# A change to a kernel

A Trainium2 kernel in raw Bass. Each change is traced through the code before it is run; then its result is given, and at the end why.

## The inputs

From the reference program:

~~~python
kernel_name = 'mk_decoder_preln_d1_seqx_r4_8a4c88'
~~~

The reference program's inputs, by name, type and shape:

~~~text
x: float32 [4, 1024, 256]
ctx_1024: float32 [4, 154, 256]
L0_attn_W_in: float32 [256, 1024]
L0_attn_conv_w: float32 [512, 4]
L0_attn_conv_b: float32 [512]
L0_attn_W_x: float32 [512, 32]
L0_attn_W_dt: float32 [512, 512]
L0_attn_b_dt: float32 [512]
L0_attn_A_log: float32 [512, 16]
L0_attn_D: float32 [512]
L0_attn_W_out: float32 [512, 256]
L0_xattn_hW: float32 [256, 256]
L0_xattn_hb: float32 [256]
L0_xattn_cW: float32 [256, 256]
L0_xattn_cb: float32 [256]
L0_xattn_qW: float32 [256, 256]
L0_xattn_qb: float32 [256]
L0_xattn_kW: float32 [256, 256]
L0_xattn_kb: float32 [256]
L0_xattn_vW: float32 [256, 256]
L0_xattn_vb: float32 [256]
L0_xattn_oW: float32 [256, 256]
L0_xattn_ob: float32 [256]
L0_ffn_norm_weight: float32 [256]
L0_ffn_gate_weight: bfloat16 [8, 256]
L0_ffn_gate_bias: bfloat16 [8]
L0_ffn_mlp1_weight: bfloat16 [8, 512, 256]
L0_ffn_mlp1_bias: bfloat16 [8, 512]
L0_ffn_mlp2_weight: bfloat16 [8, 256, 256]
L0_ffn_mlp2_bias: bfloat16 [8, 256]
~~~

## The kernel

This version passes the check below. Parts that the changes do not touch are left out, as marked.

~~~python
from contextlib import ExitStack
import concourse.bass as bass
from concourse import mybir
F32 = mybir.dt.float32
BF16 = mybir.dt.bfloat16
U32 = mybir.dt.uint32
ACT = mybir.ActivationFunctionType
ALU = mybir.AluOpType
AX_X = mybir.AxisListType.X
P = 128
HALF = 512
EPS = 1e-5
LIMIT = 7.0
ALPHA = 1.702
STEP_CAP = 30.0
def decoder_layer(nc, t, out):
    B, S, D = t["x"].shape
    DI = t["W_dt"].shape[0]
    N = t["A_log"].shape[1]
    KTAPS = t["conv_w"].shape[1]
    PAD = KTAPS - 1
    E = t["gate_wT"].shape[1]
    I = t["mlp2_wT"].shape[1]
    LK = t["ctxT"].shape[1] // B
    DK, CT, TT = D // P, DI // P, S // P
    NH = S // HALF
    TH = TT // NH
    KEYS = LK // 2
    ALLK = B * LK
    assert NH == 2 and DK == 2 and I == 2 * P and LK % 2 == 0 and KEYS <= P and E * NH == N
    bd = nc.dram_tensor("b_rows", (B * N, S), F32, kind="Internal").ap()
# ... lines 32 to 38 left out
    with ExitStack() as ctx:
        def sb(name, shape, dt=F32):
            return ctx.enter_context(nc.sbuf_tensor(name, shape, dt))
        def sem(name):
            return ctx.enter_context(nc.semaphore(name))
# ... lines 44 to 46 left out
        w_x = sb("w_x", [P, CT, 2 * N])
        conv_w = sb("conv_w_sb", [P, CT, KTAPS])
        chan = sb("chan", [P, 3, CT])
        a_neg = sb("a_neg", [P, CT * N])
        w1 = sb("w1", [P, E * DK * 2 * I], BF16)
        w2 = sb("w2", [P, E * 2 * D])
        bias1 = sb("bias1", [P, E * 4])
        bias2 = sb("bias2", [64, D])
# ... lines 55 to 59 left out
        w_qo = sb("w_qo", [P, DK, D])
        rows = sb("rows", [64, S])
        ident = sb("ident", [P, P])
        ident16 = sb("ident16", [P, P], BF16)
        ones = bias2[0:1, 0:P]
# ... lines 65 to 70 left out
        xc = sb("xc", [P, CT, S])
        dt = sb("dt", [P, CT, S])
        dtu = sb("dtu", [P, CT, S])
        b_bc = sb("b_bc", [P, NH, HALF])
        c_tok = sb("c_tok", [P, TT, N])
# ... lines 76 to 78 left out
        work = sb("work", [P, 10240])
        wbc = sb("wbc", [P, 2, HALF])
        res = sb("res", [P, TH, D])
# ... lines 82 to 89 left out
        h = work[:, 0:4096].rearrange("p (c d t) -> p c d t", c=2, d=CT)
        dbu = work[:, 4096:6144].rearrange("p (r t) -> p r t", r=4)
        ex_g = work[:, 6144:7168].rearrange("p (j t) -> p j t", j=2)
        ex_t = work[:, 7168:8192].rearrange("p (j t) -> p j t", j=2)
# ... lines 94 to 103 stand in the diff
        nf = work[:, 5120:6144].bitcast(BF16).rearrange("p (a d) -> p a d", a=TT)
        o = [6144]
        def small(*shape):
            n = 1
            for extent in shape:
# ... lines 109 to 113 left out
        lg16 = small(TT, E // 2).bitcast(BF16)
        lg, m8, i8f, comb = (small(TT, E) for _ in range(4))
        i8 = small(TT, 8).bitcast(U32)
        tw = small(4, TT)
        tden = small(1, TT)[:, 0, :]
        eq = small(2, TT, E)
        o = [0]
# ... lines 121 to 127 stand in the diff
        vT = ctxT
        fbias = part(4 * DK).rearrange("p (n k) -> p n k", n=4)
        bq = part(DK).rearrange("p (k n) -> p k n", n=1)
        o_row = part(D)
        ob_row = part(D)[0:1, :]
        a_log = part(CT * N)
# ... lines 134 to 145 stand in the diff
        w_fold = sem("w_fold")
        w_late = sem("w_late")
        passed = sem("passed")
        consts = sem("consts")
        shift_set = sem("shift_set")
        act_scaled = sem("act_scaled")
        dve_scaled = sem("dve_scaled")
        fold_ready = sem("fold_ready")
        fold_kept = sem("fold_kept")
        fold_stored = sem("fold_stored")
# ... lines 156 to 159 left out
        b_stored = sem("b_stored")
# ... lines 161 to 170 left out
        act_freed = sem("act_freed")
        dve_freed = sem("dve_freed")
        conv_done = sem("conv_done")
# ... lines 174 to 179 stand in the diff
        dbu_ready = sem("dbu_ready")
        scan_done = sem("scan_done")
        hT_ready = sem("hT_ready")
# ... lines 183 to 185 left out
        l_ready = sem("l_ready")
        t_ready = sem("t_ready")
        neg_ready = sem("neg_ready")
        lin_ready = sem("lin_ready")
        u_ready = sem("u_ready")
        a_ready = sem("a_ready")
        aw_ready = sem("aw_ready")
        p2_ready = sem("p2_ready")
# ... lines 194 to 207 left out
        halves = range(NH)
        jobs_a = ([("T", k, c) for c in halves for k in range(DK)] +
                  [("X", d, c) for d in range(CT) for c in halves] +
                  [("B", 0, c) for c in halves] + [("C", 0, 0)] +
                  [("S", d, c) for d in range(CT) for c in halves])
        jobs_c = ([("Z", d, c) for d in range(CT) for c in halves] +
                  [("Y", d, c) for d in range(CT) for c in halves] +
                  [("O", a, 0) for a in range(TT)] +
                  [("T2", k, c) for c in halves for k in range(DK)] +
                  [("Q", a, 0) for a in range(TT)] +
                  [("PT", k, c) for c in halves for k in range(2)] +
# ... lines 219 to 224 stand in the diff
        index, freed = {}, {}
        for i, job in enumerate(jobs_a + jobs_c):
            mine = job[0] in by_act
            n_freed[mine] += 1
            index[job], freed[job] = i + 1, (mine, n_freed[mine])
        def wait_apart(eng, sem, value):
            eng.wait_ge(sem, value)
            eng.sem_inc(passed, 1)
        def wait_mm(eng, b, job):
            eng.wait_ge(mm_ready, b * n_jobs + index[job])
        def wait_freed(eng, b, job):
            mine, n = freed[job]
            eng.wait_ge(act_freed if mine else dve_freed, b * n_freed[mine] + n)
        def bank_of(job):
            jobs = jobs_a if job in jobs_a else jobs_c
            return ps[:, jobs.index(job) % 8, :]
        FOLD_LOADS = 6 + 1 + 1 + 4
        fold_jobs = ([("WQH", k, 0) for k in range(DK)] + [("c", k, c) for k in range(DK) for c in range(2)] +
                     [("k", k, c) for k in range(DK) for c in range(2)] +
                     [("v", k, c) for k in range(DK) for c in range(2)] +
                     [("KQ", k, c) for k in range(DK) for c in range(2)] +
                     [("KROW", 0, c) for c in range(2)] + [("WQO", k, 0) for k in range(DK)] +
# ... lines 247 to 252 stand in the diff
        def unit(b, hf, it, par, c):
            return b * units_row + hf * (units_row // 2) + it * 4 + par * 2 + c
        def state(b, hf, it, par):
            return b * N + hf * (N // 2) + it * 2 + par
        ITS = N // 4
        DBU_CREDIT, SCAN_CREDIT, HT_CREDIT, AW_CREDIT, A_CREDIT, P2_CREDIT = 8, 4, 2, 4, 2, 4
# ... lines 259 to 279 left out
        def _(sp):
# ... lines 281 to 305 left out
            sp.dma_start(vod.rearrange("(b p) f -> p b f", p=KEYS),
                         vo_all.rearrange("p (b f) -> p b f", b=B)).then_inc(fold_stored, 16)
            sp.dma_start(k_rowd.rearrange("b (o f) -> o b f", o=1), k_row.rearrange("o (b f) -> o b f", b=B)
                         ).then_inc(fold_stored, 16)
            sp.wait_ge(fold_stored, 3 * 16)
            def phase_a(b):
# ... lines 312 to 315 left out
                sp.dma_start(kq[:, :, :], kqd[bass.ds(b * P, P), :].rearrange("p (k f) -> p k f", k=DK)
                             ).then_inc(kv_loaded, 16)
                sp.dma_start(vo[:, :, :], vod[bass.ds(b * KEYS, KEYS), :].rearrange("p (k f) -> p k f", k=2)
# ... lines 319 to 325 stand in the diff
                    wait_apart(sp, out_stored, (bp * 2 + hf) * 16 + STORE_CREDIT)
                    sp.dma_start(res[:, :, :],
                                 x2d[bass.ds(bp * S + hf * HALF, HALF), :].rearrange("(a p) d -> p a d", p=P)
                                 ).then_inc(res_loaded, 16)
                def store_out(hf):
                    wait_apart(sp, out_ready, bp * 2 + hf + 1)
                    sp.dma_start(out_rows[bass.ds(bp * S + hf * HALF, HALF), :].rearrange("(a p) d -> p a d", p=P),
                                 res[:, :, :]).then_inc(out_stored, 16)
# ... lines 334 to 367 left out
        def _(pool):
# ... lines 369 to 373 left out
            pool.memset(ones, 1.0).then_inc(consts, 1)
            pool.memset(minus_half[:, :], -0.5).then_inc(consts, 1)
            pool.iota(iota[:, 0, :], [[1, E]], base=0, channel_multiplier=0,
                      allow_small_or_imprecise_dtypes=True).then_inc(consts, 1)
            pool.wait_ge(consts, 1)
            pool.affine_select(out=ident[:, :], in_=ident[:, :], compare_op=ALU.not_equal, fill=1.0, base=0,
                               pattern=[[-1, P]], channel_multiplier=1).then_inc(consts, 1)
            pool.wait_ge(consts, 5)
            pool.tensor_copy(ident16[:, :], ident[:, :]).then_inc(consts, 1)
            def norm_scale(n):
                pool.wait_ge(ve_ready, n + 1)
                pool.tensor_tensor(rstd[:, :], ve[:, :], minus_half[:, :], ALU.pow).then_inc(rstd_ready, 1)
# ... lines 386 to 393 stand in the diff
                                           ALU.mult).then_inc(dtu_ready, 1)
            def loop(b, bp):
                def weigh(hf, it, par, c):
# ... lines 397 to 403 stand in the diff
                def body(hf, it, par, c, first):
                    if b is not None:
                        pool.wait_ge(b_loaded[c], state(b, hf, it, par) * 16 + 16)
                        pool.wait_ge(dtu_ready, b * CT * NH + CT * NH)
                        for d in range(CT):
                            pool.wait_ge(scan_done, unit(b, hf, it, par, c) * CT + d + 1)
                            pool.tensor_tensor(dbu[:, d, :], dtu[:, d, c * HALF:(c + 1) * HALF],
                                               b_bc[:, c, :], ALU.mult).then_inc(dbu_ready, 1)
# ... lines 412 to 421 left out
            def phase_c(b):
                for d in range(CT):
                    for c in halves:
                        wait_freed(pool, b, ("Y", d, c))
                        cols = slice(c * HALF, (c + 1) * HALF)
# ... lines 427 to 433 left out
        def _(act):
            act.sem_inc(g_ready, 1)
            act.sem_inc(l_ready, 1)
            for dst, name in ((qwT, "qWT"), (cwT, "cWT"), (kwT, "kWT"), (vwT, "vWT"), (owT, "oWT")):
                act.dma_start(dst, t[name].rearrange("(k p) f -> p k f", p=P)).then_inc(w_fold, 16)
            act.dma_start(hwb[:, :, 0:D], t["hW"].rearrange("(k p) f -> p k f", p=P)).then_inc(w_fold, 16)
            act.dma_start(hwb[:, :, D:D + 1], t["hb"].rearrange("(k p o) -> p k o", p=P, o=1),
                          allow_slow_non_contiguous=True).then_inc(w_fold, 16)
            act.dma_start(ctxT, t["ctxT"].rearrange("(k p) f -> p k f", p=P)).then_inc(w_fold, 16)
            for i, name in enumerate(("qb", "cb", "kb", "vb")):
                act.dma_start(fbias[:, i, :], t[name].rearrange("(k p) -> p k", p=P),
                              allow_slow_non_contiguous=True).then_inc(w_fold, 16)
            act.dma_start(ob_row, t["ob"].rearrange("(a f) -> a f", a=1)).then_inc(w_fold, 16)
            act.wait_ge(w_early, 9 * 16)
            act.activation(a_neg[:, :], a_log, ACT.Exp).then_inc(act_scaled, 1)
# ... lines 449 to 478 stand in the diff
                    wait_mm(act, b, job)
                    act.activation(xnT[:, k, c * HALF:(c + 1) * HALF], bank_of(job), ACT.Copy
                                   ).then_inc(act_freed, 1)
                def conv_in(d):
                    for c in halves:
                        wait_mm(act, b, ("X", d, c))
                        act.activation(xp[:, d % 2, PAD + c * HALF:PAD + (c + 1) * HALF],
# ... lines 486 to 507 stand in the diff
                    act.wait_ge(shift_set, 3)
                    act.wait_ge(dve_scaled, 5)
                def body(hf, it, par, c):
                    def decay(d):
                        wait_apart(act, scan_done, unit(b, hf, it, par, c) * CT + d + 3)
                        act.activation(ps[:, d % 2, :], dt[:, d, c * HALF:(c + 1) * HALF], ACT.Exp,
                                       scale=a_neg[:, bass.ds(it * 2 + (d * N + hf * (N // 2) + par), 1)]
                                       ).then_inc(exp_ready, 1)
                    def gate_in():
                        wait_apart(act, a_ready, s - 1 + A_CREDIT)
                        wait_apart(act, p1_ready, s * 2 + 1)
                        act.activation(ex_g[:, c, :], ps[:, 4, :], ACT.Relu, scale=-1.0,
                                       bias=bias1[:, bass.ds(col, 1)]).then_inc(g_ready, 1)
                    def linear_in():
                        wait_apart(act, aw_ready, s - 1 + AW_CREDIT)
                        wait_apart(act, p1_ready, s * 2 + 2)
                        act.activation(ex_l[:, c, :], ps[:, 5, :], ACT.Relu, scale=-1.0,
                                       bias=bias1[:, bass.ds(col + 2, 1)]).then_inc(l_ready, 1)
                    def gate_tanh_():
                        wait_apart(act, g_ready, s + 2)
                        act.activation(ex_t[:, c, :], ex_g[:, c, :], ACT.Tanh, scale=-ALPHA / 2,
                                       bias=shift[:, 1:2]).then_inc(t_ready, 1)
                    def negated():
                        wait_apart(act, t_ready, s + 1)
                        act.activation(ex_g[:, c, :], ex_g[:, c, :], ACT.Identity, bias=shift[:, 0:1]
                                       ).then_inc(neg_ready, 1)
                    def linear():
                        wait_apart(act, l_ready, s + 2)
                        act.activation(ex_l[:, c, :], ex_l[:, c, :], ACT.Relu, scale=-1.0,
                                       bias=shift[:, 2:3]).then_inc(lin_ready, 1)
                    if bp is not None:
# ... lines 539 to 549 stand in the diff
                            for c in halves:
                                body(hf, it, par, c)
            def phase_c(b):
                for i, (_, d, c) in enumerate(jobs_c[0:8]):
# ... lines 554 to 562 left out
                for a in range(TT):
                    act.wait_ge(negm_ready, b * TT + a + 1)
                    act.activation(probs[:, a, :], bank_of(("Q", a, 0))[:, 0:LK], ACT.Exp, scale=float(D) ** -0.5,
                                   bias=negm[:, a:a + 1], accum_out=rsum[:, a:a + 1]).then_inc(act_freed, 1)
# ... lines 567 to 589 left out
        def _(dve):
# ... lines 591 to 603 left out
            def norm(b, n, dst, done):
# ... lines 605 to 612 left out
                dve.tensor_scalar(ve[:, :], mv[:, :, 1], EPS, None, ALU.add).then_inc(ve_ready, 1)
                dve.wait_ge(rstd_ready, b * 4 + n + 1)
                for a in range(TT):
                    dve.tensor_scalar(dst[:, a, 0:D], xt[:, a, :], mv[:, a, 0:1], rstd[:, a:a + 1],
                                      ALU.subtract, ALU.mult).then_inc(done, 1)
            def phase_a(b):
                links[0] = 0
                norm(b, 0, xn, xn_ready)
                if isinstance(b, int):
# ... lines 622 to 642 stand in the diff
                        dve.wait_ge(conv_done, base + k)
                        dve.scalar_tensor_tensor(v, xp[:, d % 2, k:k + S], conv_w[:, d, k:k + 1], v,
# ... lines 645 to 679 stand in the diff
                    ta = (1 - c) * TH + a
                    n = it * 2 + (hf * (N // 2) + par - (1 if c == 0 else 0))
                    dve.wait_ge(hT_ready, u * TH + a + 1)
                    dve.scalar_tensor_tensor(stage[:, ta, :], ps[:, 2 + a % 2, :], c_tok[:, ta, bass.ds(n, 1)],
                                             stage[:, ta, :], ALU.mult, ALU.add).then_inc(hT_used, 1)
                def finalize(hf):
                    dve.wait_ge(p2_ready, unit(bp, hf, ITS - 1, 1, 1) + 1 + P2_CREDIT)
                    dve.tensor_copy(mix[:, 0:HALF], ps[:, 6, :])
                    dve.tensor_copy(mix[:, HALF:2 * HALF], ps[:, 7, :]).then_inc(mix_taken, 1)
                    dve.wait_ge(mix_taken, bp * 2 + hf + 2)
                    flat16 = xc16[:, hf * TH:(hf + 1) * TH, :].rearrange("p a d -> p (a d)")
                    dve.tensor_tensor(mix[:, :], mix[:, :], flat16, ALU.add).then_inc(mix_added, 1)
# ... lines 692 to 694 left out
                    dve.tensor_tensor(flat, mix[:, :], flat, ALU.add).then_inc(out_ready, 1)
                    wait_apart(dve, out_ready, bp * 2 + hf + 1)
                def body(hf, it, par, c, first):
                    if b is not None:
                        u = unit(b, hf, it, par, c)
                    if bp is not None:
                        s = unit(bp, hf, it, par, c)
                    for d in range(CT):
                        if b is not None:
                            dve.wait_ge(exp_ready, u * CT + d + 1)
                            dve.wait_ge(dbu_ready, u * CT + d + 1 + DBU_CREDIT)
                            start = 0.0 if c == 0 else h[:, 0, d, HALF - 1:HALF]
# ... lines 707 to 712 stand in the diff
                        if b is not None and not (hf == 0 and first):
                            accumulate(hf, it, par, c, d)
# ... lines 715 to 723 stand in the diff
                    for a in range(TH):
                        accumulate(1, ITS, 0, 0, a)
                if bp is not None:
                    finalize(1)
            def phase_c(b):
                for job in jobs_c[0:8]:
                    _, d, c = job
                    cols = slice(c * HALF, (c + 1) * HALF)
                    dve.wait_ge(gate_tanh, b * CT * NH + d * NH + c + 1)
                    dve.scalar_tensor_tensor(dt[:, d, cols], dt[:, d, cols], 1.0, bank_of(job),
                                             ALU.add, ALU.mult).then_inc(dve_freed, 1)
                for job in jobs_c[8:16]:
                    _, d, c = job
                    cols = slice(c * HALF, (c + 1) * HALF)
# ... lines 738 to 792 left out
                for n in range(2):
                    ins = dve.tensor_tensor(eq[:, n, :, :], eq[:, n, :, :],
                                            tw[:, 2 + n, :].rearrange("p (a o) -> p a o", o=1).broadcast_to([P, TT, E]),
                                            ALU.mult)
                link(b, ins)
                dve.tensor_tensor(comb[:, :, :], eq[:, 0, :, :], eq[:, 1, :, :], ALU.add).then_inc(comb_ready, 1)
                if isinstance(b, int):
                    per_row[0] = links[0]
            over_rows(dve, phase_a, loop, phase_c)
# ... lines 802 to 833 stand in the diff
                return mm
            def free_bank(b, jobs, job):
                i = jobs.index(job)
                if i >= 8:
                    wait_freed(pe, b, jobs[i - 8])
            def transposes(b, job, src, idn, n_norm):
                _, k, c = job
                bank = bank_of(job)
                for a in range(TH):
                    mm = pe.transpose(bank[:, a * P:(a + 1) * P], src[:, c * TH + a, k * P:(k + 1) * P], idn[:, :])
                return mm
            def phase_a(b):
                if not isinstance(b, int):
# ... lines 847 to 853 stand in the diff
                        transposes(b, ("T", k, c), xn, ident, 0).then_inc(mm_ready, 1)
                if isinstance(b, int):
                    pe.wait_ge(w_early, 9 * 16)
                for d in range(CT):
                    for c in halves:
                        job = ("X", d, c)
                        free_bank(b, jobs_a, job)
# ... lines 861 to 877 stand in the diff
                        job = ("S", d, c)
                        free_bank(b, jobs_a, job)
                        product(bank_of(job), [(w_dt[:, k, d * P:(d + 1) * P], xc[:, k, c * HALF:(c + 1) * HALF])
                                               for k in range(CT)]).then_inc(mm_ready, 1)
                wait_freed(pe, b, ("B", 0, NH - 1))
                wait_freed(pe, b, ("S", CT - 1, NH - 1))
            def loop(b, bp):
                if bp is not None:
                    wait_freed(pe, bp, ("CT", 0, NH - 1))
                    pe.wait_ge(dve_scaled, 5)
                def transpose_states(u, c, tiles):
                    for a in tiles:
                        pe.wait_ge(hT_used, u * TH + a + 1)
                        for d in range(CT):
                            mm = pe.transpose(ps[:, 2 + a % 2, d * P:(d + 1) * P],
# ... lines 893 to 900 left out
                def down_product(s, c, col):
                    pe.wait_ge(aw_ready, s + 1 + AW_CREDIT)
                    for a in range(TH):
                        mm = pe.matmul(ps[:, 6 + a // 2, (a % 2) * D:(a % 2 + 1) * D],
                                       ex_a[:, c, a * P:(a + 1) * P], w2[:, bass.ds(col, D)],
                                       start=False, stop=True, skip_group_check=True)
                    mm.then_inc(p2_ready, 1)
                def body(hf, it, par, c, first):
                    if bp is not None:
                        s = unit(bp, hf, it, par, c)
                        wcol = (it * 2 + par) * (DK * 2 * I) + c * P
                        for g, taken in ((0, g_ready), (1, l_ready)):
                            pe.wait_ge(taken, s + 1)
                            for k in range(DK):
                                mm = pe.matmul(ps[:, 4 + g, :], w1[:, bass.ds(wcol + (k * 2 * I + g * I), P)],
                                               nfT[:, k, hf * HALF:(hf + 1) * HALF],
                                               start=(k == 0), stop=(k == DK - 1))
                            mm.then_inc(p1_ready, 1)
# ... lines 919 to 931 stand in the diff
                        transpose_states(u, c, range(2))
                windows(pe, body)
# ... lines 934 to 940 stand in the diff
                    pe.wait_ge(mix_taken, b * 2 + 1)
                for job in jobs_c[0:8]:
                    _, d, c = job
                    product(bank_of(job), [(w_in[:, k, DI + d * P:DI + (d + 1) * P], xnT[:, k, c * HALF:(c + 1) * HALF])
                                           for k in range(DK)]).then_inc(mm_ready, 1)
                for job in jobs_c[8:16]:
                    _, d, c = job
                    free_bank(b, jobs_c, job)
                    for a in range(TH):
                        mm = pe.transpose(bank_of(job)[:, a * P:(a + 1) * P],
# ... lines 951 to 966 left out
                for a in range(TT):
# ... lines 968 to 971 left out
                    dst = bank_of(job)[:, 0:LK]
# ... lines 973 to 1030 left out
    E, I2, D = v[ffn + "mlp1_weight"].shape
# ... lines 1032 to 1054 left out
~~~

## The check

Each version is built for the chip and then run in the instruction-level simulator with its race detector on. The run must end, and the outputs must be finite and agree with the reference within bounds. A version can fail by a data race, a semaphore race, a deadlock, NaN or inf, wrong values, a read of memory that it has not written, or a refusal by the build. The simulator fills memory that was never written with NaN and refuses most reads of bytes that still belong to an earlier tile.

## Change 1, to the kernel above

~~~diff
--- before.py
+++ after.py
@@ -94,10 +94,10 @@
         ex_l = work[:, 8192:9216].rearrange("p (j t) -> p j t", j=2)
         ex_a = work[:, 9216:10240].rearrange("p (j t) -> p j t", j=2)
         xp = dtu[:, :, :].rearrange("p a s -> p (a s)")[:, 0:2 * (PAD + S)].rearrange("p (r s) -> p r s", r=2)
-        conv = work[:, 0:2048].rearrange("p (r t) -> p r t", r=2)
-        tanh = work[:, 2048:4096].rearrange("p (r t) -> p r t", r=2)
-        soft = work[:, 4096:5120].rearrange("p (r t) -> p r t", r=2)
-        b_sb = work[0:N, 5120:6144]
+        soft = work[:, 0:CT * NH * HALF].rearrange("p (r t) -> p r t", r=CT * NH)
+        bc_sb = work[0:2 * N, 4096:4096 + S]
+        TANH_AT = 8192
+        tanh = work[:, TANH_AT:TANH_AT + 2 * S].rearrange("p (r t) -> p r t", r=2)
         probs = work[:, 0:TT * LK].rearrange("p (a k) -> p a k", a=TT)
         probsT = work[:, 2048:4096].rearrange("p (k t) -> p k t", k=2)
         square = work[:, 4096:5120].bitcast(BF16).rearrange("p (a d) -> p a d", a=TT)
@@ -121,7 +121,9 @@
         def part(n):
             o[0] += n
             return work[:, o[0] - n:o[0]]
-        qwT, cwT, kwT, vwT, owT = (part(DK * D).rearrange("p (k f) -> p k f", k=DK) for _ in range(5))
+        qwT, cwT = (res[:, i * 2:i * 2 + 2, :] for i in range(2))
+        kwT, vwT = (b_bc[:, i, :].rearrange("p (k f) -> p k f", k=DK) for i in range(2))
+        owT = part(DK * D).rearrange("p (k f) -> p k f", k=DK)
         hwb = part(DK * (D + 1)).rearrange("p (k f) -> p k f", k=DK)
         wqh = part(DK * D).rearrange("p (k f) -> p k f", k=DK)
         ctxT, cT, kT = (part(DK * ALLK).rearrange("p (k f) -> p k f", k=DK) for _ in range(3))
@@ -134,12 +136,12 @@
         xc_flat = xc[:, :, :].rearrange("p a s -> p (a s)")
         stats = xc_flat[:, S:S + 6 * TT].rearrange("p (a n) -> p a n", n=6)
         mv = xc_flat[:, S + 6 * TT:S + 8 * TT].rearrange("p (a n) -> p a n", n=2)
-        bias1_raw = xc_flat[:, 0:E * 2].bitcast(BF16)
-        bias2_raw = xc_flat[:, P:P + D // 2].bitcast(BF16)
+        bias1_raw = wbc[:, 0, 0:E * 2].bitcast(BF16)
+        bias2_raw = wbc[:, 1, 0:D // 2].bitcast(BF16)
         kq_all = part(DK * ALLK).rearrange("p (b k f) -> p b k f", b=B, k=DK)
         k_row = part(ALLK)[0:1, :]
         vo_all = dt[:, :, :].rearrange("p a s -> p (a s)")[0:KEYS, E * D:E * D + 2 * B * D]
-        assert o[0] <= 10240
+        assert o[0] <= TANH_AT
         w2_raw = dt[:, :, :].rearrange("p a d -> p (a d)")[:, 0:E * D].bitcast(BF16)
         ps = ctx.enter_context(nc.psum_tensor("ps", [P, 8, HALF], F32))
         w_early = sem("w_early")
@@ -174,6 +176,7 @@
         tanh_done = sem("tanh_done")
         xc_ready = sem("xc_ready")
         cap_ready = sem("cap_ready")
+        soft_exp = sem("soft_exp")
         soft_ready = sem("soft_ready")
         dtu_ready = sem("dtu_ready")
         exp_ready = sem("exp_ready")
@@ -219,6 +222,8 @@
                   [("V", a, 0) for a in range(TT)] +
                   [("N", k, c) for c in halves for k in range(DK)] + [("G", 0, 0)] +
                   [("CT", 0, c) for c in halves])
+        jobs_s = jobs_a[-CT * NH:]
+        BATCH = CT * NH - 2
         by_act = ("T", "X", "B", "T2", "Q", "PT", "N", "CT")
         n_jobs = len(jobs_a) + len(jobs_c)
         n_freed = {True: 0, False: 0}
@@ -247,6 +252,7 @@
                      [("OROW", 0, 0)] + [("VO", i, 0) for i in range(2 * B)])
         KCH = ALLK // 2
         assert KCH <= HALF
+        FOLD_BANK = 4 + CT * NH
         def fold_at(job):
             return fold_jobs.index(job) + 1
         units_row = N * NH
@@ -319,7 +325,7 @@
                              ).then_inc(kv_loaded, 16)
                 sp.dma_start(rows[0:1, 0:LK], k_rowd[bass.ds(b, 1), :]).then_inc(kv_loaded, 16)
                 wait_freed(sp, b, ("B", 0, NH - 1))
-                sp.dma_start(bd[bass.ds(b * N, N), :], b_sb).then_inc(b_stored, 16)
+                sp.dma_start(bd[bass.ds(b * N, N), :], bc_sb[0:N, :]).then_inc(b_stored, 16)
                 wait_apart(sp, b_stored, b * 16 + 16)
             def loop(b, bp):
                 def load_res(hf):
@@ -386,8 +392,7 @@
             def phase_a(b):
                 norm_scale(b * 4)
                 pool.memset(xp[:, :, 0:PAD], 0.0).then_inc(pad_ready, 1)
-                for d in range(CT):
-                    for c in halves:
+                for _, d, c in jobs_s[0:BATCH]:
                         wait_freed(pool, b, ("S", d, c))
                         cols = slice(c * HALF, (c + 1) * HALF)
                         pool.tensor_tensor(dtu[:, d, cols], dt[:, d, cols], xc[:, d, cols],
@@ -397,7 +402,7 @@
                     s = unit(bp, hf, it, par, c)
                     if c == 0:
                         pool.wait_ge(wbc_loaded[1 - par], (bp * 2 * ITS + hf * ITS + it) * 16 + 16 * par)
-                    wait_apart(pool, p2_ready, s - 5 + P2_CREDIT)
+                    wait_apart(pool, p2_ready, s - 3 + P2_CREDIT)
                     pool.wait_ge(a_ready, s - 1 + A_CREDIT)
                     pool.tensor_tensor(ex_a[:, c, :], ex_l[:, c, :], wbc[:, 1 - par, :],
                                        ALU.mult).then_inc(aw_ready, 1)
@@ -449,30 +454,32 @@
             act.wait_ge(act_scaled, 1)
             act.activation(a_neg[:, :], a_neg[:, :], ACT.Copy, scale=-1.0).then_inc(act_scaled, 1)
             act.activation(w_out[:, :, :], w_out[:, :, :], ACT.Copy, scale=0.5).then_inc(act_scaled, 1)
-            act.wait_ge(w_fold, (FOLD_LOADS + 1) * 16)
-            for i, (what, k, c) in enumerate(fold_jobs):
-                bank = ps[:, i % 8, :]
-                keys = slice(c * KCH, (c + 1) * KCH)
-                act.wait_ge(fold_ready, i + 1)
-                if what == "WQH":
-                    act.activation(wqh[:, k, :], bank[:, 0:D], ACT.Copy)
-                    last = act.activation(bq[:, k, :], bank[:, D:D + 1], ACT.Identity, bias=fbias[:, 0, k:k + 1])
-                elif what in "ckv":
-                    dst = {"c": cT, "k": kT, "v": vT}[what]
-                    last = act.activation(dst[:, k, keys], bank[:, 0:KCH], ACT.Identity,
-                                          bias=fbias[:, 1 + "ckv".index(what), k:k + 1])
-                elif what == "KQ":
-                    last = act.activation(kq_all[:, c * (B // 2):(c + 1) * (B // 2), k, :],
-                                          bank[:, 0:KCH].rearrange("p (b f) -> p b f", b=B // 2), ACT.Copy)
-                elif what == "KROW":
-                    last = act.activation(k_row[:, keys], bank[0:1, 0:KCH], ACT.Copy)
-                elif what == "WQO":
-                    last = act.activation(w_qo[:, k, :], bank[:, 0:D], ACT.Copy)
-                elif what == "OROW":
-                    last = act.activation(o_row[0:1, :], bank[0:1, 0:D], ACT.Copy)
-                else:
-                    last = act.activation(vo_all[:, k * D:(k + 1) * D], bank[0:KEYS, 0:D], ACT.Copy)
-                last.then_inc(fold_kept, 1)
+            def keep_folded(first, last_one):
+                act.wait_ge(w_fold, (FOLD_LOADS + 1) * 16)
+                for i in range(first, min(last_one, len(fold_jobs))):
+                    what, k, c = fold_jobs[i]
+                    bank = ps[:, (FOLD_BANK + i) % 8, :]
+                    keys = slice(c * KCH, (c + 1) * KCH)
+                    act.wait_ge(fold_ready, i + 1)
+                    if what == "WQH":
+                        act.activation(wqh[:, k, :], bank[:, 0:D], ACT.Copy)
+                        last = act.activation(bq[:, k, :], bank[:, D:D + 1], ACT.Identity, bias=fbias[:, 0, k:k + 1])
+                    elif what in "ckv":
+                        dst = {"c": cT, "k": kT, "v": vT}[what]
+                        last = act.activation(dst[:, k, keys], bank[:, 0:KCH], ACT.Identity,
+                                              bias=fbias[:, 1 + "ckv".index(what), k:k + 1])
+                    elif what == "KQ":
+                        last = act.activation(kq_all[:, c * (B // 2):(c + 1) * (B // 2), k, :],
+                                              bank[:, 0:KCH].rearrange("p (b f) -> p b f", b=B // 2), ACT.Copy)
+                    elif what == "KROW":
+                        last = act.activation(k_row[:, keys], bank[0:1, 0:KCH], ACT.Copy)
+                    elif what == "WQO":
+                        last = act.activation(w_qo[:, k, :], bank[:, 0:D], ACT.Copy)
+                    elif what == "OROW":
+                        last = act.activation(o_row[0:1, :], bank[0:1, 0:D], ACT.Copy)
+                    else:
+                        last = act.activation(vo_all[:, k * D:(k + 1) * D], bank[0:KEYS, 0:D], ACT.Copy)
+                    last.then_inc(fold_kept, 1)
             def phase_a(b):
                 for job in jobs_a[0:4]:
                     _, k, c = job
@@ -486,22 +493,28 @@
                                        bank_of(("X", d, c)), ACT.Copy).then_inc(act_freed, 1)
                 def silu_tanh(d):
                     act.wait_ge(conv_done, b * CT * KTAPS + (d + 1) * KTAPS)
-                    act.activation(tanh[:, d % 2, :], conv[:, d % 2, :], ACT.Tanh).then_inc(tanh_done, 1)
+                    act.activation(tanh[:, d % 2, :], xc[:, d, :], ACT.Tanh).then_inc(tanh_done, 1)
                 conv_in(0)
                 conv_in(1)
                 for d in range(CT):
                     silu_tanh(d)
                     if d + 2 < CT:
                         conv_in(d + 2)
+                    if isinstance(b, int) and d:
+                        keep_folded((d - 1) * 8, d * 8 if d < CT - 1 else len(fold_jobs))
+                if isinstance(b, int):
+                    act.wait_ge(fold_stored, 3 * 16)
                 for c in halves:
                     wait_mm(act, b, ("B", 0, c))
-                    act.activation(b_sb[:, c * HALF:(c + 1) * HALF], bank_of(("B", 0, c))[0:N, :], ACT.Copy
+                    act.activation(bc_sb[:, c * HALF:(c + 1) * HALF], bank_of(("B", 0, c))[0:2 * N, :], ACT.Copy
                                    ).then_inc(act_freed, 1)
-                for i in range(CT * NH):
-                    act.wait_ge(cap_ready, b * CT * NH + i + 1)
-                    act.activation(soft[:, i % 2, :], soft[:, i % 2, :], ACT.Exp).then_inc(soft_ready, 1)
-                    act.wait_ge(soft_ready, b * 2 * CT * NH + 2 * i + 1)
-                    act.activation(soft[:, i % 2, :], soft[:, i % 2, :], ACT.Ln, bias=1.0).then_inc(soft_ready, 1)
+                for batch in (range(BATCH), range(BATCH, CT * NH)):
+                    for i in batch:
+                        act.wait_ge(cap_ready, b * CT * NH + i + 1)
+                        act.activation(soft[:, i, :], soft[:, i, :], ACT.Exp).then_inc(soft_exp, 1)
+                    for i in batch:
+                        act.wait_ge(soft_exp, b * CT * NH + i + 1)
+                        act.activation(soft[:, i, :], soft[:, i, :], ACT.Ln, bias=1.0).then_inc(soft_ready, 1)
                 wait_freed(act, b, ("S", CT - 1, NH - 1))
             def loop(b, bp):
                 if bp is not None:
@@ -539,11 +552,19 @@
                         s = unit(bp, hf, it, par, c)
                         col = it * 8 + (par * 4 + c)
                     expert = (gate_in, linear_in, gate_tanh_, negated, linear) if bp is not None else ()
-                    for i in range(max(CT, len(expert))):
-                        if b is not None and i < CT:
-                            decay(i)
-                        if i < len(expert):
-                            expert[i]()
+                    if b is not None:
+                        decay(0)
+                        decay(1)
+                    for step in expert[0:2]:
+                        step()
+                    if b is not None:
+                        decay(2)
+                    for step in expert[2:3]:
+                        step()
+                    if b is not None:
+                        decay(3)
+                        for step in expert[3:5]:
+                            step()
                 for hf in range(2):
                     with act.Fori(0, ITS) as it:
                         for par in range(2):
@@ -622,21 +643,12 @@
                     dve.wait_ge(w_early, 9 * 16)
                     dve.tensor_scalar(conv_w[:, :, :], conv_w[:, :, :], 0.5, None, ALU.mult).then_inc(dve_scaled, 1)
                     dve.tensor_scalar(chan[:, 0, :], chan[:, 0, :], 0.5, None, ALU.mult).then_inc(dve_scaled, 1)
-                    dve.wait_ge(w_late, 7 * 16)
-                    dve.tensor_scalar(w2[:, :], w2_raw, -0.5, None, ALU.mult).then_inc(dve_scaled, 1)
-                    dve.tensor_copy(bias2[32:32 + E, :], bias2_raw[32:32 + E, :]).then_inc(dve_scaled, 1)
-                    dve.tensor_scalar(bias1[:, :], bias1_raw[:, :], -1.0, LIMIT, ALU.mult, ALU.add
-                                      ).then_inc(dve_scaled, 1)
-                    dve.wait_ge(dve_scaled, 5)
-                    dve.wait_ge(consts, 6)
-                    dve.wait_ge(fold_stored, 3 * 16)
+                    dve.wait_ge(dve_scaled, 2)
                 def convolve(d):
                     wait_freed(dve, b, ("X", d, NH - 1))
                     if d == 0:
                         dve.wait_ge(pad_ready, b + 1)
-                    if d >= 2:
-                        dve.wait_ge(xc_ready, b * CT + d - 1)
-                    v, base = conv[:, d % 2, :], b * CT * KTAPS + d * KTAPS
+                    v, base = xc[:, d, :], b * CT * KTAPS + d * KTAPS
                     dve.tensor_scalar(v, xp[:, d % 2, 0:S], conv_w[:, d, 0:1], chan[:, 0, d:d + 1],
                                       ALU.mult, ALU.add).then_inc(conv_done, 1)
                     for k in range(1, KTAPS):
@@ -645,35 +657,48 @@
                                                  ALU.mult, ALU.add).then_inc(conv_done, 1)
                 def silu(d):
                     dve.wait_ge(tanh_done, b * CT + d + 1)
-                    dve.scalar_tensor_tensor(xc[:, d, :], tanh[:, d % 2, :], 1.0, conv[:, d % 2, :],
+                    dve.scalar_tensor_tensor(xc[:, d, :], tanh[:, d % 2, :], 1.0, xc[:, d, :],
                                              ALU.add, ALU.mult).then_inc(xc_ready, 1)
                 convolve(0)
                 for d in range(CT):
                     if d + 1 < CT:
                         convolve(d + 1)
                     silu(d)
+                if isinstance(b, int):
+                    dve.wait_ge(w_late, 7 * 16)
+                    dve.tensor_scalar(w2[:, :], w2_raw, -0.5, None, ALU.mult).then_inc(dve_scaled, 1)
+                    dve.tensor_copy(bias2[32:32 + E, :], bias2_raw[32:32 + E, :]).then_inc(dve_scaled, 1)
+                    dve.tensor_scalar(bias1[:, :], bias1_raw[:, :], -1.0, LIMIT, ALU.mult, ALU.add
+                                      ).then_inc(dve_scaled, 1)
+                    dve.wait_ge(dve_scaled, 5)
+                    dve.wait_ge(fold_stored, 3 * 16)
                 wait_mm(dve, b, ("C", 0, 0))
-                dve.tensor_copy(c_tok[:, :, :].rearrange("p a n -> p (a n)"),
-                                bank_of(("C", 0, 0))[:, 0:TT * N]).then_inc(dve_freed, 1)
+                dve.tensor_copy(c_tok[:, :, :],
+                                bank_of(("C", 0, 0)).rearrange("p (a n) -> p a n", n=2 * N)[:, 0:TT, N:2 * N]
+                                ).then_inc(dve_freed, 1)
                 dve.memset(stage[:, :, :], 0.0)
                 def cap(i):
                     job = ("S", i // NH, i % NH)
                     wait_mm(dve, b, job)
-                    if i >= 2:
-                        wait_freed(dve, b, ("S", (i - 2) // NH, i % NH))
-                    dve.tensor_scalar(soft[:, i % 2, :], bank_of(job), chan[:, 1, i // NH:i // NH + 1], STEP_CAP,
+                    dve.tensor_scalar(soft[:, i, :], bank_of(job), chan[:, 1, i // NH:i // NH + 1], STEP_CAP,
                                       ALU.add, ALU.min).then_inc(cap_ready, 1)
                 def step(i):
                     d, c = i // NH, i % NH
-                    dve.wait_ge(soft_ready, b * 2 * CT * NH + 2 * i + 2)
+                    dve.wait_ge(soft_ready, b * CT * NH + i + 1)
                     dve.scalar_tensor_tensor(dt[:, d, c * HALF:(c + 1) * HALF], bank_of(("S", d, c)),
-                                             chan[:, 1, d:d + 1], soft[:, i % 2, :],
+                                             chan[:, 1, d:d + 1], soft[:, i, :],
                                              ALU.add, ALU.max).then_inc(dve_freed, 1)
-                cap(0)
+                for i in range(BATCH):
+                    cap(i)
                 for i in range(CT * NH):
-                    if i + 1 < CT * NH:
-                        cap(i + 1)
+                    if BATCH <= i + 2 < CT * NH:
+                        cap(i + 2)
                     step(i)
+                for i in range(BATCH, CT * NH):
+                    d, c = i // NH, i % NH
+                    wait_freed(dve, b, ("S", d, c))
+                    dve.tensor_tensor(dtu[:, d, c * HALF:(c + 1) * HALF], dt[:, d, c * HALF:(c + 1) * HALF],
+                                      xc[:, d, c * HALF:(c + 1) * HALF], ALU.mult).then_inc(dtu_ready, 1)
             def loop(b, bp):
                 def accumulate(hf, it, par, c, a):
                     u = unit(b, hf, it, par, c) - 1
@@ -707,6 +732,13 @@
                             dve.tensor_tensor_scan(h[:, c, d, :], ps[:, d % 2, :], dbu[:, d, :], start,
                                                    ALU.mult, ALU.add).then_inc(scan_done, 1)
                         if bp is not None and d == CT - 1:
+                            if b is None:
+                                wait_apart(dve, t_ready, s + 1)
+                                dve.tensor_scalar(ex_g[:, c, :], ex_g[:, c, :], LIMIT, None, ALU.subtract
+                                                  ).then_inc(neg_ready, 1)
+                                dve.wait_ge(l_ready, s + 2)
+                                dve.tensor_scalar(ex_l[:, c, :], ex_l[:, c, :], 2 * LIMIT, -1.0, ALU.min, ALU.mult
+                                                  ).then_inc(lin_ready, 1)
                             wait_apart(dve, neg_ready, s + 1)
                             dve.scalar_tensor_tensor(ex_t[:, c, :], ex_t[:, c, :], 1.0, ex_g[:, c, :],
                                                      ALU.add, ALU.mult).then_inc(u_ready, 1)
@@ -715,9 +747,10 @@
                     if bp is not None:
                         wait_apart(dve, lin_ready, s + 1)
                         dve.wait_ge(u_ready, s + 1)
-                        dve.scalar_tensor_tensor(ex_l[:, c, :], ex_l[:, c, :], 1.0 - LIMIT, ex_t[:, c, :],
+                        dve.scalar_tensor_tensor(ex_l[:, c, :], ex_l[:, c, :],
+                                                 1.0 - LIMIT if b is not None else 1.0 + LIMIT, ex_t[:, c, :],
                                                  ALU.add, ALU.mult).then_inc(a_ready, 1)
-                        if hf == 1 and first:
+                        if hf == 1 and isinstance(it, int) and par * NH + c == (0 if b is not None else 1):
                             finalize(0)
                 windows(dve, body)
                 if b is not None:
@@ -802,32 +835,35 @@
         @block.tensor
         def _(pe):
             pe.sem_inc(p2_ready, P2_CREDIT)
-            pe.wait_ge(w_fold, (FOLD_LOADS + 1) * 16)
-            pe.wait_ge(consts, 6)
-            for i, (what, k, c) in enumerate(fold_jobs):
-                bank = ps[:, i % 8, :]
-                cols = slice(k * P, (k + 1) * P)
-                keys = slice(c * KCH, (c + 1) * KCH)
-                need = {"WQH": 0, "c": 0, "k": fold_at(("c", 1, 1)), "v": fold_at(("k", 1, 1)),
-                        "KQ": fold_at(("k", 1, 1)), "KROW": fold_at(("k", 1, 1)), "WQO": fold_at(("WQH", 1, 0)),
-                        "OROW": fold_at(("WQH", 1, 0)), "VO": fold_at(("OROW", 0, 0))}[what]
-                need = max(need, i - 7)
-                if need:
-                    pe.wait_ge(fold_kept, need)
-                pairs = {"WQH": lambda: [(qwT[:, q, cols], hwb[:, q, :]) for q in range(DK)],
-                         "c": lambda: [(cwT[:, q, cols], ctxT[:, q, keys]) for q in range(DK)],
-                         "k": lambda: [(kwT[:, q, cols], cT[:, q, keys]) for q in range(DK)],
-                         "v": lambda: [(vwT[:, q, cols], cT[:, q, keys]) for q in range(DK)],
-                         "KQ": lambda: [(wqh[:, q, cols], kT[:, q, keys]) for q in range(DK)],
-                         "KROW": lambda: [(bq[:, q, :], kT[:, q, keys]) for q in range(DK)],
-                         "WQO": lambda: [(wqh[:, q, cols], owT[:, q, :]) for q in range(DK)],
-                         "OROW": lambda: [(bq[:, q, :], owT[:, q, :]) for q in range(DK)] + [(ones[0:1, 0:1], ob_row)],
-                         "VO": lambda: [(vT[:, q, k * KEYS:(k + 1) * KEYS], owT[:, q, :]) for q in range(DK)]
-                               + [(ones[0:1, 0:KEYS], o_row[0:1, :])]}[what]()
-                for n, (left, right) in enumerate(pairs):
-                    dst = bank[0:left.shape[1], 0:right.shape[1]]
-                    mm = pe.matmul(dst, left, right, start=(n == 0), stop=(n == len(pairs) - 1))
-                mm.then_inc(fold_ready, 1)
+            def fold():
+                pe.wait_ge(w_fold, (FOLD_LOADS + 1) * 16)
+                pe.wait_ge(consts, 6)
+                for i, (what, k, c) in enumerate(fold_jobs):
+                    bank = ps[:, (FOLD_BANK + i) % 8, :]
+                    cols = slice(k * P, (k + 1) * P)
+                    keys = slice(c * KCH, (c + 1) * KCH)
+                    need = {"WQH": 0, "c": 0, "k": fold_at(("c", 1, 1)), "v": fold_at(("k", 1, 1)),
+                            "KQ": fold_at(("k", 1, 1)), "KROW": fold_at(("k", 1, 1)), "WQO": fold_at(("WQH", 1, 0)),
+                            "OROW": fold_at(("WQH", 1, 0)), "VO": fold_at(("OROW", 0, 0))}[what]
+                    need = max(need, i - 7)
+                    if i < 8:
+                        wait_freed(pe, 0, jobs_a[FOLD_BANK + i - 8])
+                    if need:
+                        pe.wait_ge(fold_kept, need)
+                    pairs = {"WQH": lambda: [(qwT[:, q, cols], hwb[:, q, :]) for q in range(DK)],
+                             "c": lambda: [(cwT[:, q, cols], ctxT[:, q, keys]) for q in range(DK)],
+                             "k": lambda: [(kwT[:, q, cols], cT[:, q, keys]) for q in range(DK)],
+                             "v": lambda: [(vwT[:, q, cols], cT[:, q, keys]) for q in range(DK)],
+                             "KQ": lambda: [(wqh[:, q, cols], kT[:, q, keys]) for q in range(DK)],
+                             "KROW": lambda: [(bq[:, q, :], kT[:, q, keys]) for q in range(DK)],
+                             "WQO": lambda: [(wqh[:, q, cols], owT[:, q, :]) for q in range(DK)],
+                             "OROW": lambda: [(bq[:, q, :], owT[:, q, :]) for q in range(DK)] + [(ones[0:1, 0:1], ob_row)],
+                             "VO": lambda: [(vT[:, q, k * KEYS:(k + 1) * KEYS], owT[:, q, :]) for q in range(DK)]
+                                   + [(ones[0:1, 0:KEYS], o_row[0:1, :])]}[what]()
+                    for n, (left, right) in enumerate(pairs):
+                        dst = bank[0:left.shape[1], 0:right.shape[1]]
+                        mm = pe.matmul(dst, left, right, start=(n == 0), stop=(n == len(pairs) - 1))
+                    mm.then_inc(fold_ready, 1)
             def product(bank, pairs):
                 for n, (left, right) in enumerate(pairs):
                     mm = pe.matmul(bank, left, right, start=(n == 0), stop=(n == len(pairs) - 1))
@@ -847,7 +883,7 @@
                     wait_freed(pe, b - 1, ("CT", 0, NH - 1))
                     wait_freed(pe, b - 1, ("G", 0, 0))
                 else:
-                    pe.wait_ge(fold_kept, len(fold_jobs))
+                    pe.wait_ge(consts, 6)
                 for c in halves:
                     pe.wait_ge(xn_ready, b * 2 * TT + (c + 1) * TH)
                     for k in range(DK):
@@ -861,17 +897,22 @@
                         wait_freed(pe, b, ("T", DK - 1, c))
                         product(bank_of(job), [(w_in[:, k, d * P:(d + 1) * P], xnT[:, k, c * HALF:(c + 1) * HALF])
                                                for k in range(DK)]).then_inc(mm_ready, 1)
+                if isinstance(b, int):
+                    fold()
+                    pe.wait_ge(fold_kept, len(fold_jobs))
                 pe.wait_ge(xc_ready, b * CT + CT)
                 for c in halves:
                     job = ("B", 0, c)
                     free_bank(b, jobs_a, job)
-                    product(bank_of(job)[0:N, :], [(w_x[:, d, 0:N], xc[:, d, c * HALF:(c + 1) * HALF])
+                    product(bank_of(job)[0:2 * N, :], [(w_x[:, d, :], xc[:, d, c * HALF:(c + 1) * HALF])
                                                    for d in range(CT)]).then_inc(mm_ready, 1)
                 job = ("C", 0, 0)
                 free_bank(b, jobs_a, job)
-                for a in range(TT):
-                    mm = product(bank_of(job)[:, a * N:(a + 1) * N],
-                                 [(xc[:, d, a * P:(a + 1) * P], w_x[:, d, N:2 * N]) for d in range(CT)])
+                wait_freed(pe, b, ("B", 0, NH - 1))
+                pe.sem_inc(passed, 1)
+                for a in range(TT):
+                    mm = pe.transpose(bank_of(job)[:, a * 2 * N:(a + 1) * 2 * N], bc_sb[:, a * P:(a + 1) * P],
+                                      ident[0:2 * N, 0:2 * N])
                 mm.then_inc(mm_ready, 1)
                 for d in range(CT):
                     for c in halves:
@@ -919,13 +960,14 @@
                     if b is not None and not (hf == 0 and first):
                         transpose_states(unit(b, hf, it, par, c) - 1, 1 - c, range(2, TH))
                     if bp is not None:
-                        if isinstance(it, int) and par == 0 and c == 1:
+                        lag = 1 if b is not None else 2
+                        place = par * NH + c - lag
+                        if isinstance(it, int) and place == 0:
                             bias_product(hf)
-                        if not first:
-                            down_product(s - 1, 1 - c, (it * 2 + par) * (2 * D) + (c - 1) * D
-                                         if c == 0 else (it * 2 + par) * (2 * D))
+                        if not isinstance(it, int) or place >= 0:
+                            down_product(s - lag, (c - lag) % NH, it * (4 * D) + place * D)
                         elif hf == 1:
-                            down_product(s - 1, 1 - c, (2 * E - 1) * D)
+                            down_product(s - lag, (c - lag) % NH, (2 * E + place) * D)
                     if b is not None:
                         u = unit(b, hf, it, par, c)
                         pe.wait_ge(scan_done, u * CT + CT + SCAN_CREDIT)
@@ -934,7 +976,8 @@
                 if b is not None:
                     transpose_states(unit(b, 1, ITS - 1, 1, 1), 1, range(2, TH))
                 if bp is not None:
-                    down_product(unit(bp, 1, ITS - 1, 1, 1), 1, (2 * E - 1) * D)
+                    for c in range(1 if b is not None else 0, NH):
+                        down_product(unit(bp, 1, ITS - 1, 1, c), c, (2 * E - NH + c) * D)
             def phase_c(b):
                 pe.wait_ge(hT_used, unit(b, 1, ITS - 1, 1, 1) * TH + TH + HT_CREDIT)
                 if not isinstance(b, int):
~~~

### Trace

1. Hunks in order.
   - `soft` becomes eight slots, work 0:4096. `bc_sb` is work 4096:5120 on 2N rows, and `tanh` moves to 8192:10240. `conv` is gone.
   - `qwT, cwT` move to `res`, and `kwT, vwT` to `b_bc`.
   - `bias1_raw, bias2_raw` move to `wbc`. The assert drops to 8192.
   - New names: `soft_exp`, `jobs_s`, `BATCH`, `FOLD_BANK`.
   - SP stores `bc_sb[0:N]`. Pool makes six `dtu` pieces, and its `p2_ready` wait becomes s-3.
   - ACT: `keep_folded` is interleaved, the softplus is batched, and the expert steps are reordered.
   - DVE: the scaling moves, conv works in place in `xc`, DVE makes two `dtu` pieces, and takes over negation and linear in the drain.
   - PE: `fold()` comes after X, B and C are one product plus transposes, and `down_product` gets a lag.

2. Space and sizes. `DK == 2` gives D=256. The layout `h` (c=2, 4096 columns) and the hard-coded job slices give CT=4, HALF=512, S=1024. E*NH==N and 4N state columns are consistent with N=16, E=8. Does the tighter assert hold? Four `part(512)` calls leave `part`, 2048 columns, and the limit falls by 10240-8192=2048. The new assert is therefore equivalent to the old one, which passed. `res` [P,4,256] gives two [P,2,256] views, and each 512-column `b_bc` row gives one.

3. Lifetimes of the moved weights. `res` and `b_bc` are next written by SP loads in `loop`, and SP has by then waited `fold_stored` 48, which is downstream of the kept folds. `wbc` loads belong to a later bp loop, while DVE reads the raw biases in row 0's phase_a. The loads keep the names, so the bytes are written under the new addresses before `w_late` reaches 7*16.

4. Does conv in `xc` destroy `mv` (xc row 1, columns 0:64)? The norm reads `mv` and increments `xn_ready`. `convolve(0)` waits for X freed, which needs the T transposes, which need `xn_ready` for all TT tiles. The norm reads are complete before any conv write. The bias staging, once in xc row 0, has left.

5. The removed `xc_ready` wait. Can ACT's `silu_tanh(2)` overwrite tanh slot 0 while `silu(0)` reads it? DVE order is convolve 0, 1, silu 0, convolve 2. ACT waits `conv_done` = 3*KTAPS, whose last increment follows silu(0) on DVE. The Trainium skill's PSUM page states that the VectorE queue is strict FIFO. Convolve 2 also waits on its own earlier taps, so it is not merely issued. The xp slots: `conv_in(2)` follows the `conv_done` wait of d=0. In-place silu waits `tanh_done`. Closed.

6. Fold banks. FOLD_BANK=12. jobs_a indices are T 0..3, X 4..11, B 12,13, C 14, S 15..22. Fold 0 uses bank 4 and waits for job 4 freed; fold 7 uses bank 3 and waits for job 11. Fold 8 reuses bank 4 and needs `fold_kept` 6. ACT finishes `conv_in(3)` (the last X) before `keep_folded(0,8)`, then keeps 8..16 and 16..end, in PE's order. Convolutions and silu do not wait on folds, so no cycle forms there. B starts after `fold_kept` is complete.

7. Could SP hang, waiting for folds before it loads row 0's x? Folds now follow X, which needs the norm. The lines that load `xt` are left out; the printed SP lines of `phase_a` show only kq, vo and rows loads after the fold wait. Nothing printed closes a cycle, but this remains an open risk.

8. Work overlap with the fold temporaries (below 8192). `tanh` sits above them. `bc_sb` is written by ACT after `fold_stored` 48, and `soft` by DVE after the same wait. `dt` (holding w2_raw and vo_all) is first written in `step`, after both `w2` scaling and that wait. The dropped DVE `consts` wait is covered for ident by PE's own wait.

9. B/C. The product gives [32,512] per half; ACT copies 32 rows. PE waits for B freed, then transposes [32,128] to [128,32] at a*32, 256 columns of one bank. `c_tok` takes columns 16:32 of each group: the C half. SP stores rows 0:16. Later `dbu` writes over 4096:5120 wait on `b_loaded`, after `b_stored`, and on `dtu_ready`, after the transposes.

10. Softplus. The S jobs take banks 7,0..6, all distinct. DVE runs cap 0..5, then step 0..3, then cap 6, step 4, cap 7, step 5. ACT does Exp 0..5, Ln 0..5, Exp 6,7, Ln 6,7. Step 0 needs `soft_ready` 1, which needs caps 0..5 only. S7 (index 22) needs C freed, which DVE did before any cap. No cycle.

11. `dtu_ready` has two incrementing engines, Pool 6 and DVE 2. Can different increments meet one wait? The printed wait asks for b*8+8, which is every increment of the row. Row b+1's increments from DVE follow scans that need Pool's post-wait `dbu`. All eight are required, so the set is unique.

12. Expert order in ACT: `decay(2)` still follows `linear_in`, which waits on aw of s-2. Pool's dbu for u waits only on scans of u-1, and its weigh on a(s-2). PE's p1(s) waits on g and l of s-1. No path returns to decay 2 of u.

13. Lag. `weigh` at s waits `a_ready` s+1 with credit 2, so it handles unit s-2 and overwrites the slot of s-4. Down of s-4 gives p2 = 4+s-3, exactly the new wait; the old, looser wait would not suffice with lag 2. Columns: main it=1, par 0, c 0, lag 1 gives 4D-D=3D; drain gives 2D with slot 0. Tail: drain units 14 and 15 use 14D and 15D. At hf=1, places -2 and -1 use 14D and 15D, then place 0 issues the bias at unit index 2. DVE finalizes at index 1, needing PE's index 1 product, before PE waits at index 2.

14. Drain arithmetic: ex_l = L-min(lin,L) becomes clip-L after min 2L and negation; adding 1+L gives clip+1, as in the main path. ex_g-L is minus the clipped gate. DVE waits `t_ready` and `l_ready` before writing in place, then waits its own increments. ACT's earlier `neg_ready` and `lin_ready` increments were all awaited by DVE.

15. The riskiest new access is the weigh write to `ex_a` under lag 2, closed by `s - 3 + P2_CREDIT`. The shared `dtu_ready` and the unprinted x load leave some doubt. The forecast is a pass.

Verdict before the run: it passes the check (chance of passing: 77 in 100).

### Result

The version passed the check.

## Why change 1 passed

A near version failed with a data race:

~~~text
RaceCondition: Single-core race (core 0)
WRITE(work) without proper synchronization with prior op READ(work) which is PE instruction #4080, but this WRITE is only synchronized with PE instructions through #4075.
Prior Instruction I-9325 :  PE Matmult wait:S[aw_ready]>=101 out=[dt.float32@ps_set+3072:[[4096, 128], [1, 256]]] in=[dt.float32@w2_set:[[4096, 128], [1, 256]], dt.float32@work_set+9216:[[10240, 128], [1, 128]]] start_tensor_calc=False stop_tensor_calc=True tile_size=(128, 128) tile_position=(0, 0) 
[cut]
~~~

From that version to this one:

~~~diff
--- before.py
+++ after.py
@@ -403,5 +403,5 @@
                     if c == 0:
                         pool.wait_ge(wbc_loaded[1 - par], (bp * 2 * ITS + hf * ITS + it) * 16 + 16 * par)
-                    wait_apart(pool, p2_ready, s - 5 + P2_CREDIT)
+                    wait_apart(pool, p2_ready, s - 3 + P2_CREDIT)
                     pool.wait_ge(a_ready, s - 1 + A_CREDIT)
                     pool.tensor_tensor(ex_a[:, c, :], ex_l[:, c, :], wbc[:, 1 - par, :],
~~~

The rule comes from the code: `ex_a` has two slots, so Pool's `weigh` may overwrite a slot only after `down_product` of the unit two earlier has read it.

At position s, `a_ready` >= s+1 selects unit s-2, so the previous tenant is s-4. Its product raises `p2_ready` to (s-4)+1+4 = s+1, exactly `s - 3 + P2_CREDIT`. The old wait, s-1, covered only unit s-6.

The old wait was enough in the starting kernel through another chain. With one unit of lag, PE issues the product of unit k-2 in body k-1, before the up products of unit k, on which a(k) depends. With `lag = 2` in the drain, that product follows the up products of unit k in body k, so a(k) no longer implies it.

The near version's message fits. The matmul waits `aw_ready>=101`, which is unit 96, and reads work at 9216, slot 0 of `ex_a`. It is #4080, while the write is ordered only through #4075. The writer is not named; it is likely `weigh` of unit 98 in the drain. Changing `s - 5` to `s - 3` is the whole difference between the two versions.

On a chip. No chip run of this version is shown, and a pass in the simulator leaves that open.

The trace in hindsight. Step 13 decided it: "p2 = 4+s-3" is s+1, and its remark that the old wait "would not suffice with lag 2" is what the near version's run shows.

Step 4 is false in "`mv` (xc row 1, columns 0:64)": `mv` holds 48:64 and `stats` 0:48; its ordering argument stands.

Step 6 is false in "Convolutions and silu do not wait on folds": `silu(2)` waits `tanh_done` 3, which ACT raises after `keep_folded(0, 8)` in its queue, and `silu(3)` likewise follows `keep_folded(8, 16)`. No cycle forms, because no fold waits on `silu(2)` or `silu(3)`.

Step 12 is false in "waits only on scans of u-1": `dbu` also waits `b_loaded` and `dtu_ready`, and `weigh` also `p2_ready` and, at c == 0, `wbc_loaded`.

Steps 3, 7, 13 and 14 lean on left-out loads, `bias_product` or `shift` values. The pass settles, for the simulator, the doubts over the `x` load and shared `dtu_ready`.

To carry over. When a consumer is moved one unit later in a pipeline with two buffer slots, recount the producer's credit wait against the slot's previous tenant, since an ordering that came through other instructions may have gone.
